# Move the head-output transposes and softmax-guard matmuls into spare columns of the PV bank, re-pace the filler units, and add TensorE warm-up matmuls

A Trainium2 kernel in raw Bass for eight cores, reviewed for correctness before it was run.

## The reference

~~~python
import numpy as np
import jax
import jax.numpy as jnp
def _softmax(x, axis=-1):
    return jax.nn.softmax(x, axis=axis)
def _gelu(x):
    return jax.nn.gelu(x, approximate=True)
def _silu(x):
    return jax.nn.silu(x)
def _sigmoid(x):
    return jax.nn.sigmoid(x)
def _layernorm(x, axis=-1, eps=1e-5):
    m = jnp.mean(x, axis=axis, keepdims=True)
    v = jnp.var(x, axis=axis, keepdims=True)
    return (x - m) / jnp.sqrt(v + eps)
def _scatter_add(tgt, idx, src, axis=0):
    return tgt.at[idx].add(src)
def _segment_sum(src, seg, n):
    return jax.ops.segment_sum(src, seg, n)
kernel_name = 'mk_seq_preln_d1_jaxref_1024_02a35d'
def setup_inputs(seed: int = 0):
    np.random.seed(seed)
    _w = jnp.asarray
    def _L0_attn_setup():
        import jax, jax.numpy as jnp
        import numpy as np
        import math
        D_KEY = 64
        D_VALUE = 64
        NUM_HEADS = 16
        D_MODEL = D_VALUE * NUM_HEADS
        key = jax.random.key(seed)
        ks = jax.random.split(key, 5)
        B, N = (2, 2048)
        s = 1.0 / math.sqrt(D_MODEL)
        return {'x': jax.random.normal(ks[0], (B, N, D_MODEL), dtype=jnp.float32), 'Wq': jax.random.normal(ks[1], (D_MODEL, D_KEY * NUM_HEADS), dtype=jnp.float32) * s, 'Wk': jax.random.normal(ks[2], (D_MODEL, D_KEY * NUM_HEADS), dtype=jnp.float32) * s, 'Wv': jax.random.normal(ks[3], (D_MODEL, D_MODEL), dtype=jnp.float32) * s, 'Wp': jax.random.normal(ks[4], (D_MODEL, D_MODEL), dtype=jnp.float32) * s}
    _L0_attn_in = _L0_attn_setup()
    def _L0_ffn_setup():
        import jax, jax.numpy as jnp
        import numpy as np
        D_MODEL = 1024
        key = jax.random.key(seed)
        k_x, k_w, k_a1, k_a2 = jax.random.split(key, 4)
        x = jax.random.normal(k_x, (4, 2048, D_MODEL), dtype=jnp.float32)
        weight = jax.random.normal(k_w, (D_MODEL, D_MODEL), dtype=jnp.float32) * 0.02
        aux_weight1 = jax.random.normal(k_a1, (D_MODEL, D_MODEL), dtype=jnp.float32) * 0.02
        aux_weight2 = jax.random.normal(k_a2, (D_MODEL, D_MODEL), dtype=jnp.float32) * 0.02
        bias = jnp.zeros((D_MODEL,), dtype=jnp.float32)
        return {'x': x, 'weight': weight, 'aux_weight1': aux_weight1, 'aux_weight2': aux_weight2, 'bias': bias}
    _L0_ffn_in = _L0_ffn_setup()
    _d = {
        "L0_attn_x": _L0_attn_in["x"],
        "L0_attn_Wq": _L0_attn_in["Wq"],
        "L0_attn_Wk": _L0_attn_in["Wk"],
        "L0_attn_Wv": _L0_attn_in["Wv"],
        "L0_attn_Wp": _L0_attn_in["Wp"],
        "L0_ffn_weight": _L0_ffn_in["weight"],
        "L0_ffn_aux_weight1": _L0_ffn_in["aux_weight1"],
        "L0_ffn_aux_weight2": _L0_ffn_in["aux_weight2"],
        "L0_ffn_bias": _L0_ffn_in["bias"],
    }
    _x0 = _d["L0_attn_x"]
    _d["L0_attn_x"] = jax.random.normal(jax.random.fold_in(jax.random.key(seed), 1), (8, 2048, 1024), dtype=_x0.dtype)
    del _x0
    return _d
def reference(L0_attn_x, L0_attn_Wq, L0_attn_Wk, L0_attn_Wv, L0_attn_Wp, L0_ffn_weight, L0_ffn_aux_weight1, L0_ffn_aux_weight2, L0_ffn_bias):
    def _L0_attn_ref(x, Wq, Wk, Wv, Wp):
        import jax, jax.numpy as jnp
        import numpy as np
        import math
        D_KEY = 64
        D_VALUE = 64
        NUM_HEADS = 16
        D_MODEL = D_VALUE * NUM_HEADS
        B, N, D = x.shape
        H, K, V = (NUM_HEADS, D_KEY, D_VALUE)
        scale = 1.0 / math.sqrt(K)
        q = (x @ Wq).reshape(B, N, H, K)
        k = (x @ Wk).reshape(B, N, H, K)
        v = (x @ Wv).reshape(B, N, H, V)
        scores = jnp.einsum('bnhk,bmhk->bhnm', q, k) * scale
        attn = jax.nn.softmax(scores, axis=-1)
        out = jnp.einsum('bhnm,bmhv->bnhv', attn, v).reshape(B, N, D)
        return x + out @ Wp
    def _L0_ffn_ref(x, weight, aux_weight1, aux_weight2, bias):
        import jax, jax.numpy as jnp
        import numpy as np
        D_MODEL = 1024
        h = jnp.einsum('btc,cd->btd', x, weight)
        h = jnp.einsum('btc,cd->btd', h, aux_weight1)
        h = jnp.einsum('btc,cd->btd', h, aux_weight2)
        return jnp.tanh(h + bias)
    x = L0_attn_x
    x = x + _L0_attn_ref(_layernorm(x, axis=-1), L0_attn_Wq, L0_attn_Wk, L0_attn_Wv, L0_attn_Wp)
    x = x + _L0_ffn_ref(_layernorm(x, axis=-1), L0_ffn_weight, L0_ffn_aux_weight1, L0_ffn_aux_weight2, L0_ffn_bias)
    return x
~~~

## The kernel before

This version passed the check below.

~~~python
import contextlib
from collections import deque
import numpy as np
import ml_dtypes
import concourse.bass as bass
import concourse.mybir as mybir
from concourse.bass_utils import run_bass_kernel_spmd
F32 = mybir.dt.float32
BF16 = mybir.dt.bfloat16
AF = mybir.ActivationFunctionType
ALU = mybir.AluOpType
AX = mybir.AxisListType
N = 2048
D = 1024
NT = N // 128
NK = D // 128
NP = 8
EPS = 1e-5
VW = 96
PW = 66
QC = 256
NSLOT = 3
BATCH = 2
NPB = 4
NXN = 4
NCQ = N // QC
MPI = 1024 // (2 * QC)
NU = NT // MPI
NQT = QC // 128
NPV = (NQT + 1) // 2
NFILL = 8 - 2 * NSLOT - NPV
class Sem:
    def __init__(self, handle, step):
        self.h = handle
        self.step = step
        self.n = 0
    def inc(self, instr):
        instr.then_inc(self.h, self.step)
        self.n += self.step
        return (self, self.n)
def build_program():
    nc = bass.Bass("TRN2", target_bir_lowering=False)
    x_d = nc.dram_tensor("x", [N, D], F32, kind="ExternalInput").ap()
    wqkv_d = nc.dram_tensor("wqkv", [3, NP, 128, NK * 128], F32, kind="ExternalInput").ap()
    big_d = {}
    for wn in ("w1t", "w2", "w3", "wp"):
        big_d[wn] = nc.dram_tensor(wn, [128, NK * D], F32, kind="ExternalInput").ap()
    bias_d = nc.dram_tensor("bias", [1, D], F32, kind="ExternalInput").ap()
    identb_d = nc.dram_tensor("identb", [128, 128], BF16, kind="ExternalInput").ap()
    identf_d = nc.dram_tensor("identf", [128, 128], F32, kind="ExternalInput").ap()
    out_d = nc.dram_tensor("out", [N, D], F32, kind="ExternalOutput").ap()
    ctx = contextlib.ExitStack()
    E = ctx.enter_context
    with ctx:
        def sb(name, cols, dt):
            return E(nc.sbuf_tensor(name, [128, cols], dt))
        S = sb("S", NK * N, BF16)
        aoT = sb("aoT", NP * N, BF16)
        qT = [sb(f"qT{i}", N, BF16) for i in range(2)]
        kT = [sb(f"kT{i}", N, BF16) for i in range(2)]
        v = [sb(f"v{i}", NT * 2 * VW, BF16) for i in range(2)]
        P = [sb(f"P{i}", 1024, BF16) for i in range(NPB)]
        wsl = [[sb(f"w{n}{i}", NK * 128, BF16) for i in range(2)] for n in "qkv"]
        bufA = sb("bufA", NK * D, BF16)
        bufB = sb("bufB", NK * D, BF16)
        bufC = sb("bufC", NK * D, BF16)
        xs = sb("xs", 6 * D, F32)
        xn = [sb(f"xn{i}", D, BF16) for i in range(NXN)]
        ao = [sb(f"ao{i}", QC, BF16) for i in range(2)]
        sq = [sb(f"sq{i}", N, BF16) for i in range(2)]
        identb = sb("identb_sb", 128, BF16)
        identf = sb("identf_sb", 128, F32)
        onesb = sb("onesb", 1, BF16)
        sixteenth = sb("sixteenth", 128, F32)
        biasb = sb("biasb", D, F32)
        mhalf = sb("mhalf", 1, F32)
        st6 = [sb(f"st6_{i}", 12, F32) for i in range(4)]
        mv = sb("mv", 2 * NT, F32)
        ve = sb("ve", NT, F32)
        rs = sb("rs", NT, F32)
        rs1 = sb("rs1", NT, F32)
        nm = sb("nm", NT, F32)
        ngm = sb("ngm", NT, F32)
        mv2 = sb("mv2", 2 * NT, F32)
        ve2 = sb("ve2", NT, F32)
        rs2 = sb("rs2", NT, F32)
        nm2 = sb("nm2", NT, F32)
        gm = sb("gm", 2, F32)
        g2 = sb("g2", 1, F32)
        cb = [sb(f"cb{i}", 1, F32) for i in range(2)]
        rc = [sb(f"rc{i}", 2 * NQT, F32) for i in range(2)]
        S_k = S[:].rearrange("p (k n) -> p k n", k=NK)
        ao_k = aoT[:].rearrange("p (k n) -> p k n", k=NP)
        A_k = bufA[:].rearrange("p (k n) -> p k n", k=NK)
        B_k = bufB[:].rearrange("p (k n) -> p k n", k=NK)
        C_k = bufC[:].rearrange("p (k n) -> p k n", k=NK)
        wsl_k = [[w[:].rearrange("p (k n) -> p k n", k=NK) for w in ws] for ws in wsl]
        v_h = [t[:].rearrange("p (g c) -> p g c", c=VW) for t in v]
        aoT_f = aoT[:].bitcast(F32)
        bufC_f = bufC[:].bitcast(F32)
        x_tile = [aoT_f[:, D * t:D * (t + 1)] for t in range(8)]
        x_tile += [xs[:, D * t:D * (t + 1)] for t in range(6)]
        x_tile += [bufC_f[:, D * t:D * (t + 1)] for t in range(2)]
        S_f = S[:].bitcast(F32)
        xn2T = [S[:, 1024 * i:1024 * (i + 1)].rearrange("p (k n) -> p k n", k=NK) for i in range(3)]
        th = [S_f[:, 2048 + 1024 * i:2048 + 1024 * (i + 1)] for i in range(3)]
        sc = [E(nc.psum_tensor(f"sc{i}", [128, 1024], F32)) for i in range(NSLOT)]
        pv = [E(nc.psum_tensor(f"pv{i}", [128, 512], F32)) for i in range(NPV)]
        fl = [E(nc.psum_tensor(f"fl{i}", [128, 512], F32)) for i in range(NFILL)]
        bank = []
        for t in sc:
            bank += [t[:, 0:512], t[:, 512:1024]]
        PV0 = len(bank)
        bank += [t[:] for t in pv]
        FL0 = len(bank)
        bank += [t[:] for t in fl]
        bank_b = [b.bitcast(BF16) for b in bank]
        bank_free = [None] * 8
        TE, VE, SE, SP, GP = nc.tensor, nc.vector, nc.scalar, nc.sync, nc.gpsimd
        def esem(name):
            return Sem(E(nc.semaphore(name)), 1)
        def dsem(name):
            return Sem(E(nc.semaphore(name)), 16)
        s_te, s_ve, s_se, s_gp = esem("s_te"), esem("s_ve"), esem("s_se"), esem("s_gp")
        d_c = dsem("d_c")
        d_b = dsem("d_b")
        d_x = [dsem(f"d_x{t}") for t in range(NT)]
        d_w = [[dsem(f"d_w{n}{i}") for i in range(2)] for n in "qkv"]
        d_A = [dsem(f"d_A{i}") for i in range(4)]
        d_B = [dsem(f"d_B{i}") for i in range(4)]
        d_C = [dsem(f"d_C{i}") for i in range(4)]
        d_o = [dsem(f"d_o{i}") for i in range(3)]
        waited = {}
        def need(eng, *tokens):
            for tok in tokens:
                if tok is None:
                    continue
                sem, n = tok
                if waited.get((eng, sem), 0) < n:
                    eng.wait_ge(sem.h, n)
                    waited[(eng, sem)] = n
        for t in range(NT):
            x_rows = x_d[128 * t:128 * (t + 1), :]
            d_x[t].inc(SP.dma_start(x_tile[t], x_rows))
        x_in = [(d_x[t], 16) for t in range(NT)]
        d_c.inc(SE.dma_start(identb[:], identb_d))
        const_in = d_c.inc(SE.dma_start(identf[:], identf_d))
        def load_slice(n, p):
            return d_w[n][p % 2].inc(GP.dma_start(wsl[n][p % 2][:], wqkv_d[n, p]))
        w_in = {}
        half_in = s_gp.inc(GP.memset(mhalf[:], -0.5))
        need(SE, half_in)
        s_se.inc(SE.activation(nm2[:, 0:1], mhalf[:, 0:1], AF.Identity))
        GP.memset(sixteenth[:], -1.0 / 16.0)
        GP.memset(onesb[:], 1.0)
        for i in range(2):
            gp_ones = s_gp.inc(GP.memset(v[i][:], 1.0))
        def load_quarter(dst, sems, wn, i, after):
            need(GP, *after)
            return sems[i].inc(GP.dma_start(dst[:, 2048 * i:2048 * (i + 1)], big_d[wn][:, 2048 * i:2048 * (i + 1)]))
        def load_big(dst, sems, wn):
            return [load_quarter(dst, sems, wn, i, []) for i in range(4)]
        quarters = deque()
        ring = {"banks": list(range(8)), "i": 0}
        def next_bank():
            b = ring["banks"][ring["i"] % len(ring["banks"])]
            ring["i"] += 1
            need(TE, bank_free[b])
            return b
        S_in = [[] for _ in range(4)]
        k_in, q_in, v_in = {}, {}, {}
        proj_mm = {}
        sq_in = {}
        g_mm = {}
        def proj_mms(n, p, g, b):
            need(TE, w_in[(n, p)], *S_in[g])
            for k in range(NK):
                ins = TE.matmul(bank[b], wsl_k[n][p % 2][:, k, :], S_k[:, k, 512 * g:512 * (g + 1)],
                                start=(k == 0), stop=(k == NK - 1))
                if k < NK - 1:
                    yield 1
            proj_mm[(n, p)] = s_te.inc(ins)
        def evict_qk(n, p, g, b, eng, sem):
            dst = (qT, kT)[n][p % 2][:, 512 * g:512 * (g + 1)]
            need(eng, proj_mm[(n, p)], qk_done.get(p - 2))
            (q_in, k_in)[n][(p, g)] = bank_free[b] = sem.inc(
                SE.copy(dst, bank[b]) if eng is SE else VE.tensor_copy(dst, bank[b]))
        def square(n, p, g):
            src = (qT, kT)[n][p % 2][:, 512 * g:512 * (g + 1)]
            need(VE, (q_in, k_in)[n][(p, g)], g_mm.get((n, p - 1)))
            sq_in[(n, p, g)] = s_ve.inc(VE.tensor_mul(sq[n][:, 512 * g:512 * (g + 1)], src, src))
        def unit_k(p, g, squared=True):
            b = next_bank()
            yield from proj_mms(1, p, g, b)
            evict_qk(1, p, g, b, VE, s_ve)
            if squared:
                square(1, p, g)
            yield 1
        def unit_q(p, g):
            b = next_bank()
            yield from proj_mms(0, p, g, b)
            evict_qk(0, p, g, b, VE, s_ve)
            square(0, p, g)
            yield 1
        def v_mms(p, g, b):
            need(TE, w_in[(2, p)], *S_in[g])
            for j in range(4):
                t = 4 * g + j
                for k in range(NK):
                    ins = TE.matmul(bank[b][:, 128 * j:128 * (j + 1)], S_k[:, k, 128 * t:128 * (t + 1)],
                                    wsl_k[2][p % 2][:, k, :], start=(k == 0), stop=(k == NK - 1),
                                    skip_group_check=True)
                    if (j, k) != (3, NK - 1):
                        yield 0.25
            proj_mm[(2, p)] = s_te.inc(ins)
        def evict_v(p, g, b, eng, sem):
            dst = v_h[p % 2][:, 8 * g:8 * (g + 1), 0:64]
            src = bank[b].rearrange("p (g c) -> p g c", c=64)
            need(eng, proj_mm[(2, p)], pv_done.get(p - 2), gp_ones)
            v_in[(p, g)] = bank_free[b] = sem.inc(
                SE.copy(dst, src) if eng is SE else VE.tensor_copy(dst, src))
        def unit_v(p, g):
            b = next_bank()
            yield from v_mms(p, g, b)
            evict_v(p, g, b, VE, s_ve)
            yield 0.25
        def run(unit):
            for _ in unit:
                pass
        g_in = {}
        cb_in = {}
        def guard1(p, b):
            for n in range(2):
                need(TE, gp_ones, *[sq_in[(n, p, g)] for g in range(4)])
                for t in range(NT):
                    ins = TE.matmul(bank[b][:, 256 + NT * n + t:256 + NT * n + t + 1],
                                    sq[n][:, 128 * t:128 * (t + 1)],
                                    onesb[:], start=True, stop=True, skip_group_check=True)
                g_mm[(n, p)] = s_te.inc(ins)
            def evict():
                need(VE, g_mm[(1, p)], g_in.get("gm_read"))
                g_in["gm"] = bank_free[b] = s_ve.inc(VE.tensor_reduce(
                    gm[:], bank[b][:, 256:256 + 2 * NT].rearrange("p (n t) -> p n t", n=2), AX.X, ALU.max))
            return evict
        def guard2(p, b):
            need(TE, g_in["gm"], const_in)
            mm = g_in["gm_read"] = s_te.inc(TE.transpose(bank[b][0:2, 256:384], gm[:], identf[:]))
            def evict():
                need(VE, mm, g_in.get("g2_read"))
                g_in["g2"] = bank_free[b] = s_ve.inc(VE.reduce_max(g2[0:2, :], bank[b][0:2, 256:384], axis=AX.X))
            return evict
        def guard3(p, b):
            need(TE, g_in["g2"], gp_ones)
            mm = g_in["g2_read"] = s_te.inc(TE.matmul(bank[b][:, 256:257], sixteenth[0:2, :], g2[0:2, :],
                                                      start=True, stop=True))
            def evict():
                need(VE, mm, exp_done.get(p - 2))
                cb_in[p] = bank_free[b] = s_ve.inc(VE.tensor_copy(cb[p % 2][:], bank[b][:, 256:257]))
            return evict
        fold = {"w12": [], "w123": {}}
        def unit_w12(e, ch):
            b = next_bank()
            for k in range(NK):
                need(TE, A_in[k // 2], B_in[k // 2])
                ins = TE.matmul(bank[b], B_k[:, k, 128 * e:128 * (e + 1)],
                                A_k[:, k, 512 * ch:512 * (ch + 1)], start=(k == 0), stop=(k == NK - 1))
                if k < NK - 1:
                    yield 1
            fold["w12_mm"] = s_te.inc(ins)
            need(VE, fold["w12_mm"])
            fold["w12_in"] = bank_free[b] = s_ve.inc(
                VE.tensor_copy(C_k[:, e, 512 * ch:512 * (ch + 1)], bank[b]))
            if (e, ch) == (NK - 1, 1):
                fold["w3_in"] = []
                for i in range(4):
                    quarters.append(lambda t, i=i: fold["w3_in"].append(
                        load_quarter(bufA, d_A, "w3", i, [fold["w12_mm"], t])))
            yield 1
        def unit_w123(ct, fh):
            b = next_bank()
            need(TE, fold["w12_in"])
            for k in range(NK):
                need(TE, fold["w3_in"][k // 2])
                ins = TE.matmul(bank[b], C_k[:, k, 128 * ct:128 * (ct + 1)],
                                A_k[:, k, 512 * fh:512 * (fh + 1)], start=(k == 0), stop=(k == NK - 1))
                if k < NK - 1:
                    yield 1
            fold["w123_mm"] = s_te.inc(ins)
            need(VE, fold["w123_mm"], fold["w12_mm"])
            fold["w123_in"] = bank_free[b] = s_ve.inc(
                VE.tensor_copy(B_k[:, ct, 512 * fh:512 * (fh + 1)], bank[b]))
            if (ct, fh) == (NK - 1, 1):
                fold["wp_in"] = []
                for i in range(4):
                    quarters.append(lambda t, i=i: fold["wp_in"].append(
                        load_quarter(bufC, d_C, "wp", i, [fold["w123_mm"], t])))
            yield 1
        qk_mm, exp_in, pv_mm = {}, {}, {}
        qk_done, exp_done, pv_done = {}, {}, {}
        norm_in, ao_mm, aoT_in = {}, {}, {}
        iters = [(p, c, u) for p in range(NP) for c in range(NCQ) for u in range(NU)]
        def emit_qk(t):
            p, c, u = iters[t]
            s = t % NSLOT
            need(TE, bank_free[2 * s], bank_free[2 * s + 1])
            need(TE, q_in[(p, (QC * c) // 512)])
            for i in range(MPI):
                m = MPI * u + i
                need(TE, k_in[(p, m // 4)])
                for h in range(2):
                    ins = TE.matmul(sc[s][:, 512 * h + QC * i:512 * h + QC * (i + 1)],
                                    kT[p % 2][64 * h:64 * (h + 1), 128 * m:128 * (m + 1)],
                                    qT[p % 2][64 * h:64 * (h + 1), QC * c:QC * (c + 1)],
                                    start=True, stop=True, tile_position=(64 * h, 0),
                                    skip_group_check=True)
            qk_mm[t] = s_te.inc(ins)
            qk_done[p] = qk_mm[t]
        def emit_exp(t):
            p, c, u = iters[t]
            s = t % NSLOT
            need(SE, qk_mm[t], cb_in[p], pv_mm.get(t - NPB))
            exp_in[t] = s_se.inc(SE.activation(P[t % NPB][:], sc[s][:], AF.Exp,
                                               bias=cb[p % 2][:], scale=0.125))
            bank_free[2 * s] = bank_free[2 * s + 1] = exp_done[p] = exp_in[t]
        def emit_pv(t):
            p, c, u = iters[t]
            need(TE, exp_in[t])
            if u == 0:
                need(TE, bank_free[PV0])
            for i in range(MPI):
                m = MPI * u + i
                need(TE, v_in[(p, m // 4)])
                for qt in range(NQT):
                    for h in range(2):
                        col = PW * (qt * 2 + h)
                        off = 512 * h + QC * i + 128 * qt
                        ins = TE.matmul(bank[PV0][:, col:col + 65],
                                        P[t % NPB][:, off:off + 128],
                                        v[p % 2][:, VW * (2 * m + h):VW * (2 * m + h) + 65],
                                        start=(u == 0 and i == 0 and qt == 0 and h == 0),
                                        stop=(u == NU - 1 and i == MPI - 1), skip_group_check=True)
            pv_mm[t] = s_te.inc(ins)
            pv_done[p] = pv_mm[t]
        def emit_norm(p, c):
            i = (p * NCQ + c) % 2
            nb = 2 * NQT
            need(VE, pv_done[p], norm_in.get((p * NCQ + c) - 2))
            sums = bank[PV0][:, 0:PW * nb].rearrange("p (g c) -> p g c", c=PW)
            m = s_ve.inc(VE.reciprocal(rc[i][:], sums[:, :, 64]))
            need(VE, m, ao_mm.get((p * NCQ + c) - 2))
            norm_in[p * NCQ + c] = bank_free[PV0] = s_ve.inc(VE.tensor_tensor(
                ao[i][:].rearrange("p (g c) -> p g c", c=64), sums[:, :, 0:64],
                rc[i][:].unsqueeze(2).to_broadcast([128, nb, 64]), ALU.mult))
        def turn_ao(p, c, b):
            i = (p * NCQ + c) % 2
            need(TE, norm_in[p * NCQ + c], const_in)
            for qt in range(NQT):
                ins = TE.transpose(bank_b[b][:, 128 * qt:128 * (qt + 1)],
                                   ao[i][:, 128 * qt:128 * (qt + 1)], identb[:])
            ao_mm[p * NCQ + c] = s_te.inc(ins)
            def evict():
                need(VE, ao_mm[p * NCQ + c])
                aoT_in[(p, c)] = bank_free[b] = s_ve.inc(
                    VE.tensor_copy(ao_k[:, p, QC * c:QC * (c + 1)], bank_b[b][:, 0:QC]))
            return evict
        xr = {}
        x1_in, add_done, x2_in, xn2_in, t2_mm, xn2T_in, ff_mm, tanh_in, th_in, out_in = ({} for _ in range(10))
        xn_read = {}
        wp_add = {}
        stage = {"tail": False}
        late = []
        norm_later = []
        def scalar_soon(thunk):
            if stage["tail"]:
                thunk()
            else:
                late.append(thunk)
        def reload(t):
            need(SP, add_done.get(t - 6), xn_in[8 + t % 6])
            xr[t] = d_x[t].inc(SP.dma_start(xs[:, D * (t % 6):D * (t % 6 + 1)], x_d[128 * t:128 * (t + 1), :]))
        def x1_tile(t):
            return xs[:, D * (t % 6):D * (t % 6 + 1)]
        def emit_base(t):
            need(GP, xr[t], rs1_in)
            x1_in[t] = s_gp.inc(GP.tensor_scalar(x1_tile(t), x1_tile(t), rs1[:, t:t + 1], nm[:, t:t + 1],
                                                 ALU.mult, ALU.add))
        def unit_wp(t, fh):
            b = next_bank()
            need(TE, *fold["wp_in"], aoT_in[(NP - 1, (128 * t) // QC)])
            for k in range(NK):
                ins = TE.matmul(bank[b], ao_k[:, k, 128 * t:128 * (t + 1)],
                                C_k[:, k, 512 * fh:512 * (fh + 1)], start=(k == 0), stop=(k == NK - 1))
                if k < NK - 1:
                    yield 1
            mm = s_te.inc(ins)
            need(VE, mm, x1_in[t])
            xh = x1_tile(t)[:, 512 * fh:512 * (fh + 1)]
            wp_add[(t, fh)] = bank_free[b] = s_ve.inc(VE.tensor_add(xh, xh, bank[b]))
            need(VE, wp_add[(t, fh)])
            st = st6[t % 4]
            m = s_ve.inc(VE.bn_stats(st[:, 6 * fh:6 * (fh + 1)], xh))
            if fh == 1:
                need(VE, m)
                m = s_ve.inc(VE.bn_aggr(mv2[:, 2 * t:2 * t + 2], st[:]))
                need(VE, m)
                m = s_ve.inc(VE.tensor_scalar(ve2[:, t:t + 1], mv2[:, 2 * t + 1:2 * t + 2], EPS, None, ALU.add))
                need(GP, m, gp_ones)
                m = s_gp.inc(GP.tensor_tensor(rs2[:, t:t + 1], ve2[:, t:t + 1], mhalf[:, 0:1], ALU.pow))
                need(GP, m)
                m = s_gp.inc(GP.tensor_scalar(nm2[:, t:t + 1], mv2[:, 2 * t:2 * t + 1], rs2[:, t:t + 1],
                                              -1.0, ALU.mult, ALU.mult))
                def normalise():
                    if stage["tail"]:
                        need(SE, m, xn_read.get(t - NXN), wp_add[(t, 1)])
                        xn2_in[t] = s_se.inc(SE.activation(xn[t % NXN][:], x1_tile(t), AF.Identity,
                                                           bias=nm2[:, t:t + 1], scale=rs2[:, t:t + 1]))
                    else:
                        need(GP, m, xn_read.get(t - NXN), wp_add[(t, 1)])
                        xn2_in[t] = s_gp.inc(GP.tensor_scalar(xn[t % NXN][:], x1_tile(t), rs2[:, t:t + 1],
                                                              nm2[:, t:t + 1], ALU.mult, ALU.add))
                if stage["tail"]:
                    norm_later.append(normalise)
                else:
                    normalise()
            yield 1
        def unit_t2(t):
            b = next_bank()
            need(TE, xn2_in[t])
            for k in range(NK):
                ins = TE.transpose(bank_b[b][:, 128 * k:128 * (k + 1)], xn[t % NXN][:, 128 * k:128 * (k + 1)],
                                   identb[:])
                if k < NK - 1:
                    yield 0.25
            xn_read[t] = s_te.inc(ins)
            eng, sem = (SE, s_se) if stage["tail"] else (VE, s_ve)
            need(eng, xn_read[t], ff_mm.get(t - 3), proj_mm[(0, NP - 1)], proj_mm[(1, NP - 1)],
                 proj_mm[(2, NP - 1)])
            dst, src = S[:, 1024 * (t % 3):1024 * (t % 3 + 1)], bank_b[b][:, 0:1024]
            xn2T_in[t] = bank_free[b] = sem.inc(SE.copy(dst, src) if stage["tail"] else VE.tensor_copy(dst, src))
            yield 0.25
        def last_tile():
            t = NT - 1
            sums = []
            def add_and_store(h, c0, w, m):
                need(VE, m)
                m = s_ve.inc(VE.tensor_add(h, h, x1_tile(t)[:, c0:c0 + w]))
                need(SP, m)
                d_o[t % 3].inc(SP.dma_start(out_d[128 * t:128 * (t + 1), c0:c0 + w], h))
            for c0, w in ((0, 512), (512, 256), (768, 256)):
                b = next_bank()
                need(TE, fold["w123_in"], xn2T_in[t])
                for k in range(NK):
                    ins = TE.matmul(bank[b][:, 0:w], xn2T[t % 3][:, k, :], B_k[:, k, c0:c0 + w],
                                    start=(k == 0), stop=(k == NK - 1))
                ff_mm[t] = s_te.inc(ins)
                need(VE, ff_mm[t], out_in.get(t - 3), bias_in)
                h = th[t % 3][:, c0:c0 + w]
                m = bank_free[b] = s_ve.inc(VE.tensor_add(h, bank[b][:, 0:w], biasb[:, c0:c0 + w]))
                need(SE, m)
                m = s_se.inc(SE.activation(h, h, AF.Tanh))
                sums.append((h, c0, w, m))
                if c0 == 768:
                    for args in sums:
                        add_and_store(*args)
            return
            yield
        def unit_ff(t, fh):
            b = next_bank()
            need(TE, fold["w123_in"], xn2T_in[t])
            for k in range(NK):
                ins = TE.matmul(bank[b], xn2T[t % 3][:, k, :], B_k[:, k, 512 * fh:512 * (fh + 1)],
                                start=(k == 0), stop=(k == NK - 1))
                if k < NK - 1:
                    yield 1
            ff_mm[t] = s_te.inc(ins)
            need(VE, ff_mm[t], out_in.get(t - 3), bias_in)
            h = th[t % 3][:, 512 * fh:512 * (fh + 1)]
            m0 = bank_free[b] = s_ve.inc(VE.tensor_add(h, bank[b], biasb[:, 512 * fh:512 * (fh + 1)]))
            def rest():
                need(SE, m0)
                m = s_se.inc(SE.activation(h, h, AF.Tanh))
                need(GP, m, wp_add[(t, fh)])
                add_done[t] = s_gp.inc(GP.tensor_add(h, h, x1_tile(t)[:, 512 * fh:512 * (fh + 1)]))
                if fh == 1:
                    need(SP, add_done[t])
                    out_in[t] = d_o[t % 3].inc(SP.dma_start(out_d[128 * t:128 * (t + 1), :], th[t % 3]))
                    if t + 6 < NT:
                        reload(t + 6)
            scalar_soon(rest)
            yield 1
        t1_mm = {}
        xn_in = {}
        xn1 = [xn[i] if i < NXN else P[i - NXN] for i in range(2 * NXN)]
        def ln1_tile(t):
            need(VE, x_in[t])
            st = st6[t % 4]
            for h in range(2):
                m = s_ve.inc(VE.bn_stats(st[:, 6 * h:6 * (h + 1)], x_tile[t][:, 512 * h:512 * (h + 1)]))
            need(VE, m)
            m = s_ve.inc(VE.bn_aggr(mv[:, 2 * t:2 * t + 2], st[:]))
            need(VE, m)
            s_ve.inc(VE.tensor_scalar(ngm[:, t:t + 1], mv[:, 2 * t:2 * t + 1], -1.0, None, ALU.mult))
            m = s_ve.inc(VE.tensor_scalar(ve[:, t:t + 1], mv[:, 2 * t + 1:2 * t + 2], EPS, None, ALU.add))
            need(GP, m, gp_ones)
            m = s_gp.inc(GP.tensor_tensor(rs[:, t:t + 1], ve[:, t:t + 1], mhalf[:, 0:1], ALU.pow))
            if t % 4 == 0:
                need(GP, m)
                nm_in[t] = s_gp.inc(GP.tensor_tensor(nm[:, t:t + 1], ngm[:, t:t + 1], rs[:, t:t + 1], ALU.mult))
                return
            eng, sem = (VE, s_ve) if t == NT - 1 else (GP, s_gp)
            need(eng, m, t1_mm.get(t - 2 * NXN))
            xn_in[t] = sem.inc(eng.tensor_scalar(xn1[t % (2 * NXN)][:], x_tile[t], ngm[:, t:t + 1],
                                                 rs[:, t:t + 1], ALU.add, ALU.mult))
        nm_in = {}
        def ln1_se(t):
            need(SE, nm_in[t], t1_mm.get(t - 2 * NXN))
            xn_in[t] = s_se.inc(SE.activation(xn1[t % (2 * NXN)][:], x_tile[t], AF.Identity,
                                              bias=nm[:, t:t + 1], scale=rs[:, t:t + 1]))
        def ln1_turn(t, eng, sem):
            b = next_bank()
            need(TE, xn_in[t], const_in)
            for k in range(NK):
                ins = TE.transpose(bank_b[b][:, 128 * k:128 * (k + 1)],
                                   xn1[t % (2 * NXN)][:, 128 * k:128 * (k + 1)], identb[:])
            t1_mm[t] = s_te.inc(ins)
            need(eng, t1_mm[t])
            dst = S_k[:, :, 128 * t:128 * (t + 1)]
            src = bank_b[b][:, 0:1024].rearrange("p (k n) -> p k n", k=NK)
            bank_free[b] = sem.inc(SE.copy(dst, src) if eng is SE else VE.tensor_copy(dst, src))
            S_in[t // 4].append(bank_free[b])
        def first_proj(n, p, g):
            b = next_bank()
            run(v_mms(p, g, b) if n == 2 else proj_mms(n, p, g, b))
            return b
        need(GP, x_in[0])
        w_in[(1, 0)] = load_slice(1, 0)
        for t in range(4):
            ln1_tile(t)
            if t == 0:
                ln1_se(0)
            if t == 1:
                w_in[(0, 0)] = load_slice(0, 0)
            ln1_turn(t, SE, s_se)
        w_in[(2, 0)] = load_slice(2, 0)
        for g in range(NT // 4 - 1):
            t0 = 4 * g + 4
            ln1_tile(t0)
            ln1_tile(t0 + 1)
            ln1_se(t0)
            bk = first_proj(1, 0, g)
            bq = first_proj(0, 0, g)
            evict_qk(1, 0, g, bk, SE, s_se)
            ln1_turn(t0, SE, s_se)
            evict_qk(0, 0, g, bq, SE, s_se)
            ln1_turn(t0 + 1, SE, s_se)
            ln1_tile(t0 + 2)
            ln1_tile(t0 + 3)
            if g == 0:
                w_in[(1, 1)] = load_slice(1, 1)
                ln1_turn(6, SE, s_se)
                ln1_turn(7, SE, s_se)
                evict_v(0, 0, first_proj(2, 0, 0), SE, s_se)
            elif g == 1:
                bv = first_proj(2, 0, 1)
                ln1_turn(10, SE, s_se)
                evict_v(0, 1, bv, SE, s_se)
                ln1_turn(11, SE, s_se)
                evict_qk(1, 1, 0, first_proj(1, 1, 0), SE, s_se)
            else:
                for h in range(3):
                    square(1, 0, h)
                    square(0, 0, h)
                ln1_turn(14, SE, s_se)
                bv = first_proj(2, 0, 2)
                ln1_turn(15, VE, s_ve)
                evict_v(0, 2, bv, SE, s_se)
                evict_qk(1, 1, 1, first_proj(1, 1, 1), SE, s_se)
        b = first_proj(1, 0, 3)
        evict_qk(1, 0, 3, b, VE, s_ve)
        square(1, 0, 3)
        b = first_proj(0, 0, 3)
        evict_qk(0, 0, 3, b, SE, s_se)
        square(0, 0, 3)
        evict_qk(1, 1, 2, first_proj(1, 1, 2), SE, s_se)
        ring["banks"] = [7, 4, 5, 6]
        ring["i"] = 0
        b = next_bank()
        values = v_mms(0, 3, b)
        for _ in range(8):
            next(values)
        guard1(0, next_bank())()
        for t in range(BATCH):
            emit_qk(t)
        guard2(0, next_bank())()
        for _ in range(8):
            next(values)
        guard3(0, next_bank())()
        run(values)
        evict_v(0, 3, b, VE, s_ve)
        for g in range(3):
            square(1, 1, g)
        need(GP, x_in[NT - 1])
        for n in (0, 2):
            w_in[(n, 1)] = load_slice(n, 1)
        A_in = load_big(bufA, d_A, "w1t")
        B_in = load_big(bufB, d_B, "w2")
        bias_in = d_b.inc(GP.dma_start(biasb[:], bias_d.partition_broadcast(128)))
        need(VE, xn_in[NT - 4], xn_in[NT - 2])
        s_ve.inc(VE.tensor_mul(nm[:], ngm[:], rs[:]))
        rs1_in = s_ve.inc(VE.tensor_scalar(rs1[:], rs[:], 1.0, None, ALU.add))
        ring["banks"] = [FL0]
        units = deque()
        cur = []
        def advance(cost):
            while not cur and units:
                unit = units.popleft()
                c = next(unit, None)
                if c is not None:
                    cur.append(unit)
                    cost -= c
            while cur and cost > 0:
                c = next(cur[0], None)
                if c is None:
                    cur.pop()
                else:
                    cost -= c
        def finish():
            if cur:
                run(cur.pop())
        folds = deque()
        for j in range(16):
            folds.append(lambda j=j: unit_w12(j // 2, j % 2))
        for j in range(16):
            folds.append(lambda j=j: unit_w123(j // 2, j % 2))
        N_FOLD = [8, 4, 4, 4, 4, 4, 4]
        def queue_pair(p):
            if p > 0:
                units.append(unit_v(p, 3))
            if p + 1 == NP:
                return
            mine = [folds.popleft() for _ in range(N_FOLD[p])]
            for g in range(3 if p == 0 else 0, 4):
                units.append(unit_k(p + 1, g))
            for g in range(4):
                units.append(unit_q(p + 1, g))
            last = [lambda g=g: unit_v(p + 1, g) for g in range(3)]
            for make in (mine + last if p == NP - 2 else last + mine):
                units.append(make())
        LAG = 3
        def end_step(t):
            while norm_later:
                norm_later.pop(0)()
            if 6 <= t + 2 < NT:
                scalar_soon(lambda: emit_base(t + 2))
            return
            yield
        def push_tail(t):
            units.append(unit_wp(t, 0))
            if t >= LAG:
                units.append(unit_ff(t - LAG, 0))
            units.append(unit_wp(t, 1))
            if t >= LAG:
                units.append(unit_ff(t - LAG, 1))
            if t >= 1:
                units.append(unit_t2(t - 1))
            units.append(end_step(t))
        def push_chunk(c):
            for t in range((QC * c) // 128, (QC * (c + 1)) // 128):
                push_tail(t)
        guards = {5: guard1, 6: guard2, 7: guard3}
        n_iter = len(iters)
        PERP = NCQ * NU
        for t0 in range(0, n_iter, BATCH):
            p, c, u = iters[t0]
            step = u // BATCH
            if t0 % PERP == 0:
                queue_pair(p)
                extra = len(units) - 2 * NCQ if p + 1 < NP else 0
                if p == NP - 2:
                    need(SP, pv_mm[t0 - 1])
                    for t in range(6):
                        reload(t)
                        emit_base(t)
            if (c, step) == (1, 0) and p + 2 < NP:
                for n in (1, 0, 2):
                    need(GP, proj_mm[(n, p)])
                    w_in[(n, p + 2)] = load_slice(n, p + 2)
            if quarters and step % 2 and (step == 1 or p >= NP - 2):
                quarters.popleft()(pv_mm[t0 - 1])
            for t in range(t0, t0 + BATCH):
                emit_exp(t)
            while late:
                late.pop(0)()
            for t in range(t0 + BATCH, min(t0 + 2 * BATCH, n_iter)):
                emit_qk(t)
            if step == 0:
                advance(5)
            elif step == 2:
                finish()
                b, done = None, []
                prev = (p, c - 1) if c else (p - 1, NCQ - 1)
                if prev[0] >= 0:
                    b = next_bank()
                    done.append(turn_ao(*prev, b))
                if p + 1 < NP and c in guards:
                    done.append(guards[c](p + 1, b))
                if done:
                    need(VE, (s_te, s_te.n))
                for evict in done:
                    evict()
                if p == NP - 1 and c:
                    push_chunk(c - 1)
            else:
                finish()
            for t in range(t0, t0 + BATCH):
                emit_pv(t)
            if step == NU // BATCH - 1:
                emit_norm(p, c)
            if step == 2:
                advance(4)
            elif step == 1 and extra > 0 and c in (1, 3):
                extra -= 1
                advance(8)
                finish()
        while late:
            late.pop(0)()
        finish()
        stage["tail"] = True
        ring["banks"] = list(range(8))
        ring["i"] = FL0
        for _ in range(2):
            run(units.popleft())
        turn_ao(NP - 1, NCQ - 1, next_bank())()
        push_chunk(NCQ - 1)
        for t, fh in ((NT - 3, 0), (NT - 3, 1), (NT - 2, 0)):
            units.append(unit_ff(t, fh))
        units.append(unit_t2(NT - 1))
        units.append(unit_ff(NT - 2, 1))
        units.append(last_tile())
        while units:
            run(units.popleft())
        for s in d_o:
            SP.wait_ge(s.h, s.n)
        nc.all_engine_barrier()
    return nc
_NC_CACHE = {}
def _get_nc():
    if "nc" not in _NC_CACHE:
        _NC_CACHE["nc"] = build_program()
    return _NC_CACHE["nc"]
def _rows(w):
    w = np.asarray(w, dtype=np.float32)
    return np.ascontiguousarray(w.reshape(NK, 128, -1).transpose(1, 0, 2).reshape(128, -1))
def _slices(w):
    w = np.asarray(w, dtype=np.float32)
    return w.reshape(NK, 128, NP, 128).transpose(2, 1, 0, 3).reshape(NP, 128, NK * 128)
def kernel(L0_attn_x, L0_attn_Wq, L0_attn_Wk, L0_attn_Wv, L0_attn_Wp,
           L0_ffn_weight, L0_ffn_aux_weight1, L0_ffn_aux_weight2, L0_ffn_bias):
    x = np.ascontiguousarray(np.asarray(L0_attn_x, dtype=np.float32))
    shared = {
        "wqkv": np.ascontiguousarray(np.stack([_slices(L0_attn_Wq), _slices(L0_attn_Wk), _slices(L0_attn_Wv)])),
        "wp": _rows(L0_attn_Wp),
        "w1t": _rows(np.asarray(L0_ffn_weight, dtype=np.float32).T),
        "w2": _rows(L0_ffn_aux_weight1),
        "w3": _rows(L0_ffn_aux_weight2),
        "bias": np.ascontiguousarray(np.asarray(L0_ffn_bias, dtype=np.float32).reshape(1, D)),
        "identb": np.eye(128, dtype=ml_dtypes.bfloat16),
        "identf": np.eye(128, dtype=np.float32),
    }
    nc = _get_nc()
    in_maps = [{"x": np.ascontiguousarray(x[b]), **shared} for b in range(8)]
    res = run_bass_kernel_spmd(nc, in_maps, core_ids=list(range(8)))
    return np.stack([r["out"] for r in res.results], axis=0)
~~~

## The change

The attention loop keeps one filler PSUM bank for projection and weight-folding units, and the transposes and guard steps used to compete for it. The change puts those small matmuls in the unused columns of the PV accumulator bank. They are issued without `start`, so they do not disturb the open PV sums, and the transpose area is zeroed by VectorE between uses. The filler bank is then free for one unit per two steps, squares are deferred through `soon`, and dummy matmuls keep TensorE busy during the first layernorm.

~~~diff
--- before.py
+++ after.py
@@ -17,8 +17,10 @@
 NP = 8
 EPS = 1e-5
 VW = 96
 PW = 66
+TA = 4 * PW
+GA = TA + 128
 QC = 256
 NSLOT = 3
 BATCH = 2
 NPB = 4
@@ -188,21 +190,19 @@
         def square(n, p, g):
             src = (qT, kT)[n][p % 2][:, 512 * g:512 * (g + 1)]
             need(VE, (q_in, k_in)[n][(p, g)], g_mm.get((n, p - 1)))
             sq_in[(n, p, g)] = s_ve.inc(VE.tensor_mul(sq[n][:, 512 * g:512 * (g + 1)], src, src))
-        def unit_k(p, g, squared=True):
+        soon = []
+        def unit_k(p, g):
             b = next_bank()
             yield from proj_mms(1, p, g, b)
             evict_qk(1, p, g, b, VE, s_ve)
-            if squared:
-                square(1, p, g)
-            yield 1
+            soon.append(lambda: square(1, p, g))
         def unit_q(p, g):
             b = next_bank()
             yield from proj_mms(0, p, g, b)
             evict_qk(0, p, g, b, VE, s_ve)
-            square(0, p, g)
-            yield 1
+            soon.append(lambda: square(0, p, g))
         def v_mms(p, g, b):
             need(TE, w_in[(2, p)], *S_in[g])
             for j in range(4):
                 t = 4 * g + j
@@ -222,42 +222,40 @@
         def unit_v(p, g):
             b = next_bank()
             yield from v_mms(p, g, b)
             evict_v(p, g, b, VE, s_ve)
-            yield 0.25
         def run(unit):
             for _ in unit:
                 pass
         g_in = {}
         cb_in = {}
-        def guard1(p, b):
+        def guard1(p, b, own):
             for n in range(2):
-                need(TE, gp_ones, *[sq_in[(n, p, g)] for g in range(4)])
+                need(TE, gp_ones, bank_free[b], *[sq_in[(n, p, g)] for g in range(4)])
                 for t in range(NT):
-                    ins = TE.matmul(bank[b][:, 256 + NT * n + t:256 + NT * n + t + 1],
+                    ins = TE.matmul(bank[b][:, GA + NT * n + t:GA + NT * n + t + 1],
                                     sq[n][:, 128 * t:128 * (t + 1)],
-                                    onesb[:], start=True, stop=True, skip_group_check=True)
+                                    onesb[:], start=own, stop=True, skip_group_check=True)
                 g_mm[(n, p)] = s_te.inc(ins)
-            def evict():
-                need(VE, g_mm[(1, p)], g_in.get("gm_read"))
-                g_in["gm"] = bank_free[b] = s_ve.inc(VE.tensor_reduce(
-                    gm[:], bank[b][:, 256:256 + 2 * NT].rearrange("p (n t) -> p n t", n=2), AX.X, ALU.max))
-            return evict
-        def guard2(p, b):
-            need(TE, g_in["gm"], const_in)
-            mm = g_in["gm_read"] = s_te.inc(TE.transpose(bank[b][0:2, 256:384], gm[:], identf[:]))
-            def evict():
-                need(VE, mm, g_in.get("g2_read"))
-                g_in["g2"] = bank_free[b] = s_ve.inc(VE.reduce_max(g2[0:2, :], bank[b][0:2, 256:384], axis=AX.X))
-            return evict
-        def guard3(p, b):
-            need(TE, g_in["g2"], gp_ones)
-            mm = g_in["g2_read"] = s_te.inc(TE.matmul(bank[b][:, 256:257], sixteenth[0:2, :], g2[0:2, :],
-                                                      start=True, stop=True))
-            def evict():
-                need(VE, mm, exp_done.get(p - 2))
-                cb_in[p] = bank_free[b] = s_ve.inc(VE.tensor_copy(cb[p % 2][:], bank[b][:, 256:257]))
-            return evict
+            need(VE, g_mm[(1, p)], g_in.get("gm_read"))
+            g_in["gm"] = bank_free[b] = s_ve.inc(VE.tensor_reduce(
+                gm[:], bank[b][:, GA:GA + 2 * NT].rearrange("p (n t) -> p n t", n=2), AX.X, ALU.max))
+        def guard2(p, b, own):
+            need(TE, g_in["gm"], const_in, bank_free[b])
+            mm = g_in["gm_read"] = s_te.inc(TE.matmul(bank[b][0:2, TA:TA + 128], gm[:], identf[:],
+                                                      start=own, stop=True, skip_group_check=True))
+            need(VE, mm, g_in.get("g2_read"))
+            m = g_in["g2"] = s_ve.inc(VE.reduce_max(g2[0:2, :], bank[b][0:2, TA:TA + 128], axis=AX.X))
+            if not own:
+                need(VE, m)
+                m = s_ve.inc(VE.memset(bank[b][:, TA:TA + 128], 0.0))
+            bank_free[b] = m
+        def guard3(p, b, own):
+            need(TE, g_in["g2"], gp_ones, bank_free[b])
+            mm = g_in["g2_read"] = s_te.inc(TE.matmul(bank[b][:, GA:GA + 1], sixteenth[0:2, :], g2[0:2, :],
+                                                      start=own, stop=True, skip_group_check=True))
+            need(VE, mm, exp_done.get(p - 2))
+            cb_in[p] = bank_free[b] = s_ve.inc(VE.tensor_copy(cb[p % 2][:], bank[b][:, GA:GA + 1]))
         fold = {"w12": [], "w123": {}}
         def unit_w12(e, ch):
             b = next_bank()
             for k in range(NK):
@@ -274,9 +272,8 @@
                 fold["w3_in"] = []
                 for i in range(4):
                     quarters.append(lambda t, i=i: fold["w3_in"].append(
                         load_quarter(bufA, d_A, "w3", i, [fold["w12_mm"], t])))
-            yield 1
         def unit_w123(ct, fh):
             b = next_bank()
             need(TE, fold["w12_in"])
             for k in range(NK):
@@ -293,9 +290,8 @@
                 fold["wp_in"] = []
                 for i in range(4):
                     quarters.append(lambda t, i=i: fold["wp_in"].append(
                         load_quarter(bufC, d_C, "wp", i, [fold["w123_mm"], t])))
-            yield 1
         qk_mm, exp_in, pv_mm = {}, {}, {}
         qk_done, exp_done, pv_done = {}, {}, {}
         norm_in, ao_mm, aoT_in = {}, {}, {}
         iters = [(p, c, u) for p in range(NP) for c in range(NCQ) for u in range(NU)]
@@ -323,11 +319,9 @@
                                                bias=cb[p % 2][:], scale=0.125))
             bank_free[2 * s] = bank_free[2 * s + 1] = exp_done[p] = exp_in[t]
         def emit_pv(t):
             p, c, u = iters[t]
-            need(TE, exp_in[t])
-            if u == 0:
-                need(TE, bank_free[PV0])
+            need(TE, exp_in[t], bank_free[PV0])
             for i in range(MPI):
                 m = MPI * u + i
                 need(TE, v_in[(p, m // 4)])
                 for qt in range(NQT):
@@ -350,20 +344,31 @@
             need(VE, m, ao_mm.get((p * NCQ + c) - 2))
             norm_in[p * NCQ + c] = bank_free[PV0] = s_ve.inc(VE.tensor_tensor(
                 ao[i][:].rearrange("p (g c) -> p g c", c=64), sums[:, :, 0:64],
                 rc[i][:].unsqueeze(2).to_broadcast([128, nb, 64]), ALU.mult))
-        def turn_ao(p, c, b):
+        def turn_half(p, c, qt):
+            i = (p * NCQ + c) % 2
+            area = bank[PV0][:, TA:TA + 128]
+            need(TE, norm_in[p * NCQ + c], const_in, bank_free[PV0])
+            mm = ao_mm[p * NCQ + c] = s_te.inc(TE.matmul(area, ao[i][:, 128 * qt:128 * (qt + 1)], identb[:],
+                                                         start=False, stop=True, skip_group_check=True))
+            need(VE, mm)
+            m = aoT_in[(p, c)] = s_ve.inc(VE.tensor_copy(
+                ao_k[:, p, QC * c + 128 * qt:QC * c + 128 * (qt + 1)], area))
+            if qt < NQT - 1:
+                need(VE, m)
+                m = s_ve.inc(VE.memset(area, 0.0))
+            bank_free[PV0] = m
+        def turn_last(p, c, b):
             i = (p * NCQ + c) % 2
             need(TE, norm_in[p * NCQ + c], const_in)
             for qt in range(NQT):
                 ins = TE.transpose(bank_b[b][:, 128 * qt:128 * (qt + 1)],
                                    ao[i][:, 128 * qt:128 * (qt + 1)], identb[:])
-            ao_mm[p * NCQ + c] = s_te.inc(ins)
-            def evict():
-                need(VE, ao_mm[p * NCQ + c])
-                aoT_in[(p, c)] = bank_free[b] = s_ve.inc(
-                    VE.tensor_copy(ao_k[:, p, QC * c:QC * (c + 1)], bank_b[b][:, 0:QC]))
-            return evict
+            mm = ao_mm[p * NCQ + c] = s_te.inc(ins)
+            need(VE, mm)
+            aoT_in[(p, c)] = bank_free[b] = s_ve.inc(
+                VE.tensor_copy(ao_k[:, p, QC * c:QC * (c + 1)], bank_b[b][:, 0:QC]))
         xr = {}
         x1_in, add_done, x2_in, xn2_in, t2_mm, xn2T_in, ff_mm, tanh_in, th_in, out_in = ({} for _ in range(10))
         xn_read = {}
         wp_add = {}
@@ -421,9 +426,8 @@
                 if stage["tail"]:
                     norm_later.append(normalise)
                 else:
                     normalise()
-            yield 1
         def unit_t2(t):
             b = next_bank()
             need(TE, xn2_in[t])
             for k in range(NK):
@@ -436,9 +440,8 @@
             need(eng, xn_read[t], ff_mm.get(t - 3), proj_mm[(0, NP - 1)], proj_mm[(1, NP - 1)],
                  proj_mm[(2, NP - 1)])
             dst, src = S[:, 1024 * (t % 3):1024 * (t % 3 + 1)], bank_b[b][:, 0:1024]
             xn2T_in[t] = bank_free[b] = sem.inc(SE.copy(dst, src) if stage["tail"] else VE.tensor_copy(dst, src))
-            yield 0.25
         def last_tile():
             t = NT - 1
             sums = []
             def add_and_store(h, c0, w, m):
@@ -486,9 +489,8 @@
                     out_in[t] = d_o[t % 3].inc(SP.dma_start(out_d[128 * t:128 * (t + 1), :], th[t % 3]))
                     if t + 6 < NT:
                         reload(t + 6)
             scalar_soon(rest)
-            yield 1
         t1_mm = {}
         xn_in = {}
         xn1 = [xn[i] if i < NXN else P[i - NXN] for i in range(2 * NXN)]
         def ln1_tile(t):
@@ -531,8 +533,11 @@
         def first_proj(n, p, g):
             b = next_bank()
             run(v_mms(p, g, b) if n == 2 else proj_mms(n, p, g, b))
             return b
+        need(TE, const_in)
+        for _ in range(20):
+            TE.matmul(bank[7][:, 0:128], identb[:], identb[:], start=True, stop=True)
         need(GP, x_in[0])
         w_in[(1, 0)] = load_slice(1, 0)
         for t in range(4):
             ln1_tile(t)
@@ -540,8 +545,10 @@
                 ln1_se(0)
             if t == 1:
                 w_in[(0, 0)] = load_slice(0, 0)
             ln1_turn(t, SE, s_se)
+            for _ in range((8, 12, 14, 8)[t]):
+                TE.matmul(bank[7][:, 0:128], identb[:], identb[:], start=True, stop=True)
         w_in[(2, 0)] = load_slice(2, 0)
         for g in range(NT // 4 - 1):
             t0 = 4 * g + 4
             ln1_tile(t0)
@@ -587,15 +594,15 @@
         b = next_bank()
         values = v_mms(0, 3, b)
         for _ in range(8):
             next(values)
-        guard1(0, next_bank())()
+        guard1(0, next_bank(), True)
         for t in range(BATCH):
             emit_qk(t)
-        guard2(0, next_bank())()
+        guard2(0, next_bank(), True)
         for _ in range(8):
             next(values)
-        guard3(0, next_bank())()
+        guard3(0, next_bank(), True)
         run(values)
         evict_v(0, 3, b, VE, s_ve)
         for g in range(3):
             square(1, 1, g)
@@ -674,9 +681,8 @@
             p, c, u = iters[t0]
             step = u // BATCH
             if t0 % PERP == 0:
                 queue_pair(p)
-                extra = len(units) - 2 * NCQ if p + 1 < NP else 0
                 if p == NP - 2:
                     need(SP, pv_mm[t0 - 1])
                     for t in range(6):
                         reload(t)
@@ -692,46 +698,34 @@
             while late:
                 late.pop(0)()
             for t in range(t0 + BATCH, min(t0 + 2 * BATCH, n_iter)):
                 emit_qk(t)
-            if step == 0:
-                advance(5)
-            elif step == 2:
+            if cur and step % 2:
                 finish()
-                b, done = None, []
-                prev = (p, c - 1) if c else (p - 1, NCQ - 1)
-                if prev[0] >= 0:
-                    b = next_bank()
-                    done.append(turn_ao(*prev, b))
-                if p + 1 < NP and c in guards:
-                    done.append(guards[c](p + 1, b))
-                if done:
-                    need(VE, (s_te, s_te.n))
-                for evict in done:
-                    evict()
-                if p == NP - 1 and c:
-                    push_chunk(c - 1)
             else:
-                finish()
+                advance(4)
             for t in range(t0, t0 + BATCH):
                 emit_pv(t)
-            if step == NU // BATCH - 1:
+            prev = (p, c - 1) if c else (p - 1, NCQ - 1)
+            if step == 0 and p + 1 < NP and c in guards:
+                guards[c](p + 1, PV0, False)
+            elif step in (1, 2) and prev[0] >= 0:
+                turn_half(*prev, step - 1)
+                if step == 2 and p == NP - 1 and c:
+                    push_chunk(c - 1)
+            elif step == NU // BATCH - 1:
                 emit_norm(p, c)
-            if step == 2:
-                advance(4)
-            elif step == 1 and extra > 0 and c in (1, 3):
-                extra -= 1
-                advance(8)
-                finish()
+            while soon:
+                soon.pop(0)()
         while late:
             late.pop(0)()
         finish()
         stage["tail"] = True
         ring["banks"] = list(range(8))
         ring["i"] = FL0
         for _ in range(2):
             run(units.popleft())
-        turn_ao(NP - 1, NCQ - 1, next_bank())()
+        turn_last(NP - 1, NCQ - 1, next_bank())
         push_chunk(NCQ - 1)
         for t, fh in ((NT - 3, 0), (NT - 3, 1), (NT - 2, 0)):
             units.append(unit_ff(t, fh))
         units.append(unit_t2(NT - 1))
~~~

## The check

The check is the build for the chip, then a run in the instruction-level simulator with its race detector on. The run must end, and the outputs must be finite and agree with the reference within bounds. The ways it can end:

A. it passes
B. a data race: two accesses to the same memory (SBUF, PSUM or DRAM) that nothing orders, a PSUM bank conflict among them
C. a semaphore race: a wait that different increments can meet, or an increment or clear that is not ordered with a wait and can change what the wait sees
D. deadlock or hang: instructions wait on each other for ever, whether the build finds the cycle, the simulator stops, or the run times out
E. NaN or inf turns up in an output or on the way
F. wrong values: finite, but they differ from the reference by more than the check allows
G. a read of memory that was never written or still holds another tile's data, or an access out of bounds
H. the build refuses the kernel: no space, an operand or instruction that the hardware rules do not allow, or a check of the builder such as low-precision accumulation
I. the chip stops the program with an error

## The review, before the run

**Written-bits in the PV bank (least trusted place).** PV blocks sit at columns 0, 66, 132 and 198, each 65 wide, so they end at 262. `TA = 264` gives the area 264..391, and `GA = 392` gives 392..423. All are disjoint and inside 512.

The only `start=True` in the loop on this bank is the first PV matmul of a chunk (`u == 0 and i == 0 and qt == 0 and h == 0`). It spans 128 partitions, so it clears the bits of the whole bank. The Trainium skill's PSUM page states that the zero region is the full 2 KiB bank, and the old PV blocks at 66, 132 and 198 already depended on it.

- Step 0: `guards[c]` runs after that clear. guard1 and guard3 write each GA column once per chunk, so they overwrite.
- guard2 writes partitions 0:2 of the TA area. The bits may be set for all of quadrant 0. All 128 partitions are then zeroed with `VE.memset`, so step 1 either overwrites or adds onto zero.
- Step 1: `turn_half(.., 0)` is followed by a memset. Step 2: `turn_half(.., 1)` adds onto zero. The next chunk's start clears the bits again.

**Ordering on bank 6.** `emit_pv` now has `need(TE, exp_in[t], bank_free[PV0])` on every call, not only at `u == 0`. Each guard and `turn_half` waits `bank_free` before its matmul. VectorE waits the matmul token, and the last VectorE access becomes the new `bank_free`. Copy-then-memset has `need(VE, m)` between. No TensorE write can overlap a VectorE access of this bank.

**Operand forms.** `matmul(area, ao, identb)` is `ao.T` in fp32, exact for bf16 values, copied to the same `ao_k` columns as before. guard2 is `gm.T @ I`, shape [2,128]. All of these carry `skip_group_check`.

**Unit budget.** A q, k or fold unit yields seven times, a v unit 31 times at 0.25 each. `advance(4)` issues four matmuls (sixteen of a v unit) and `finish()` the rest, so there are two units per chunk and 16 per pair. Pair 0 queues 1+4+3+8 = 16. Pairs 1..6 queue 1+4+4+3+4 = 16.

For p ≥ 1, q(p+1,3) takes slot 8, ending at c=4 step 1, where `soon` emits its square. guard1 needs it at c=5 step 0. v(p,3) ends at c=0 step 1 and is first needed at step 3. The `w3` quarters load by pair 3, c=3; their first reader is at c=6. The last `wp` quarter loads at pair 7, c=0 step 1. No dictionary key is read early.

**End of pair 7.** The pacing drifts here. A `unit_ff` completed by the final `finish()` would append `rest` to `late` after its last drain. The trace is:

- (1,3)–(2,0) wp(0,0); (2,1)–(2,2) wp(0,1); (2,3)–(3,0) wp(1,0); (3,1)–(3,2) wp(1,1).
- (3,3) t2(0) whole; (4,0)–(4,3) wp(2,0) and wp(2,1); (5,0) t2(1) whole.
- (5,1)–(5,2) wp(3,0); (5,3)–(6,0) ff(0,0); (6,1)–(6,2) wp(3,1); (6,3)–(7,0) ff(0,1).
- (7,1) t2(2) whole; (7,2)–(7,3) wp(4,0).

`cur` is empty at the end, and both `rest` thunks were drained inside the loop. This holds by schedule, not by construction, but it holds. Tail order is also sound: t2(3) has `xn2_in[3]`, and reload(6) precedes emit_base(6).

**Buffer reuse.** `ao_mm` keeps the qt=1 token, so `emit_norm` two chunks later waits for both halves. `sq` is overwritten only after `g_mm` of the previous pair. Slice reloads at (1,0) follow v(p,3).

**Warm-up matmuls.** They read `identb` after `const_in` and write bank 7. The first real user is `ln1_turn(5)` (ring position 7), after every warm-up in TensorE order. The repeated unsynchronised writes are same-engine, and TensorE matmuls complete in program order. A strict detector is the remaining doubt.

**Deadlock.** Every `need` names a token already emitted, so the waits are acyclic.

Chances: A 84, B 5, C 1, D 1, E 1, F 4, G 1, H 3, I 0.
Forecast: A

## The result

The version passed the check. It also gave the right result on a Trainium2 chip.

## Which parts matter

Each of these was run through the same check:

- the change without its part at lines 490 to 544 (from `yield 1`) of the kernel before: passed the check

## Why

The riskiest move puts the transposes and guard matmuls into bank 6 (`PV0`) while a PV sum is open there.

**Columns.** PV blocks start at 0, 66, 132 and 198 and are 65 wide, so the last written column is 262. `TA` is 264 and its area ends at 391. `GA` is 392 and guard1 uses 32 columns, to 423. Nothing overlaps and all lie below 512.

**Written-bits.** The Trainium skill's PSUM page says that `first_mm` clears the bits of the whole 2 KiB bank in the quadrants it writes. Inside the loop the only such write to bank 6 is the chunk's first PV matmul (`start=(u == 0 and i == 0 and qt == 0 and h == 0)`), which covers all 128 partitions.
- The guards run at step 0, after that clear, and pass `False` for `own`. They overwrite, and the open PV blocks keep their bits.
- The first `turn_half` finds clear bits, or set bits over zeros after guard2.
- The second `turn_half` adds onto the zeros of `VE.memset(area, 0.0)`.
- With `start=True` in `turn_half`, the PV bits would be cleared, and later PV matmuls would overwrite their partial sums.
- Without the memset, the second half would be added to the first.

**guard2's memset.** The matmul writes partitions 0:2, but the memset covers `bank[b][:, TA:TA + 128]`. The same page says that a matmul write on trn2 sets bits for the whole 32-partition quadrant. A memset of two partitions would let the next transpose add onto old data in partitions 2 to 31. That smaller memset is not run.

**Bank 6 between engines.** `need(TE, exp_in[t], bank_free[PV0])` now runs on every `emit_pv`. VectorE reads or clears the bank after step 0 (where a guard runs) and after steps 1 and 2, and each of these leaves its last token in `bank_free[PV0]`. Under the old `if u == 0:` guard, the next step's PV matmuls could overlap those accesses. That slip is not run.

**Reuse of `ao` and `aoT`.** `ao_mm` and `aoT_in` end as the tokens of `qt` 1. Each engine completes in order on its own counter, so waiting for the later half covers the earlier one.

**Pacing.** A q, k or fold unit issues eight matmuls, four in `advance(4)` and four in `finish()` (a v unit sixteen and sixteen), so each of pairs 0 to 6 has 16 slots and queues 16 units. For pairs 1 to 6 the last q unit is the ninth, ending at c = 4, step 1. `soon` emits its square there, and guard1 reads it at c = 5, step 0.

In the last pair the last unit run is `unit_wp(4, 0)`, which ends at c = 7, step 3, so `cur` is empty after the loop. Had `unit_ff(0, 1)` still been half done in `cur` there, the last `finish()` would have completed it and its `rest` would have gone to `late` after the last drain. `reload(6)` would not have been called, and `emit_base(6)` would have failed on `xr[6]` at build time. This is a count on the code; no run forces that case.

**Warm-ups.** These matmuls write bank 7 from TensorE alone, after `need(TE, const_in)`. No engine reads their results. Banks are taken in order from 0: four turns, two projections, `ln1_turn(4)`, then `ln1_turn(5)` on bank 7, whose transposes follow in TensorE order.

**What the runs settle.** The full version passed and was right on a chip. The run without lines 490 to 544 kept `unit_ff`'s trailing `yield 1` and had no warm-ups, and it also passed. So correctness depends on neither, and the pacing survived the shift which that extra yield causes in the last pair. No run isolates the bank-6 parts, and no timing is shown.

## On a chip

This version also gave the right result on a Trainium2 chip, so what the simulator left open did not spoil the outcome there. A simulator pass alone would not show whether its written-bits follow the quadrant-wide rule measured in the Trainium skill's PSUM page, on which guard2's full-height memset rests. Whether the warm-up matmuls gain any time is shown by nothing above.

## The review in hindsight

The forecast was right. The deciding step was the written-bits trace: one bank-wide clear per chunk, writes without `start` after it, and zeroed columns before any second write to them in the chunk. It noted that guard2 may set bits for "all of quadrant 0" and checked that the memset spans all 128 partitions, which is the detail easiest to pass over.

The second decisive step was seeing that `bank_free[PV0]` is now waited for on every `emit_pv`. The slot-by-slot trace of the last pair was also worth its length: it showed that `cur` holds no `unit_ff` at the end and rightly said "by schedule, not by construction".

The remaining doubt, a strict detector on the warm-up writes, was closed by the full run with the warm-ups in place.

One small gap: guard2 changed from a transpose to an fp32 matmul with `identf`, and the review gave its shape but not its numerics. Any rounding there would move only `cb`. That bias is the same for every key of a query, so it cancels, up to rounding, when `emit_norm` divides by the sums.

## What to carry to other kernels

When small matmuls move into spare columns of a bank with an open accumulation group, check three things: that none of them clears the bank's bits, that each finds clear bits or zeros, and that any zeroing covers every partition of each written quadrant. When another engine begins to touch that bank in the middle of the group, the accumulating matmuls must wait for it on every trip, not only on the first, and it must wait for them. When yields or pacing change, count units against slots up to the last trip and see what the final drain leaves behind.
